# Three-layer compressed interaction network with dense top tower over gathered embeddings

A Trainium2 kernel in raw Bass, and a series of changes to it. Each change is traced through the code, then its result is given.

The kernel takes 512 samples as four chunks of 128, each split into four groups of four tiles of eight samples, with the middle chunks in `Fori` loops. The gpsimd queue gathers embeddings and adds up ScalarE's weighted products; TensorE transposes the embeddings, forms layer one in `c_ps`, layer two in the four banks of `y_ps`, and layer three and the top tower in `m_ps`. ScalarE and VectorE empty PSUM, split values into high and low `F32R` parts, and weight the layer-two results by embedding values. While one group runs through its 40 slots, the products, transposes and layer one of the next group are interleaved with it, and the sync queue spreads `xhl` into the two halves of `xd`. Explicit semaphores, with counts computed from chunk, group, tile and slot, order every exchange between engines.

## The inputs

The reference program's inputs, by name, type and shape:

~~~text
dense_ctx: float32 [512, 16]
ids: int32 [512, 39]
tbl_0: float32 [12500, 16]
tbl_1: float32 [125000, 16]
tbl_2: float32 [125000, 16]
tbl_3: float32 [125000, 16]
tbl_4: float32 [1250, 16]
tbl_5: float32 [12500, 16]
tbl_6: float32 [12500, 16]
tbl_7: float32 [12500, 16]
tbl_8: float32 [1250, 16]
tbl_9: float32 [125000, 16]
tbl_10: float32 [1000, 16]
tbl_11: float32 [1250, 16]
tbl_12: float32 [1250, 16]
tbl_13: float32 [12500, 16]
tbl_14: float32 [12500, 16]
tbl_15: float32 [1250, 16]
tbl_16: float32 [12500, 16]
tbl_17: float32 [1000, 16]
tbl_18: float32 [1000, 16]
tbl_19: float32 [125000, 16]
tbl_20: float32 [1250, 16]
tbl_21: float32 [12500, 16]
tbl_22: float32 [12500, 16]
tbl_23: float32 [12500, 16]
tbl_24: float32 [1250, 16]
tbl_25: float32 [12500, 16]
tbl_26: float32 [1000, 16]
tbl_27: float32 [1000, 16]
tbl_28: float32 [1000, 16]
tbl_29: float32 [12500, 16]
tbl_30: float32 [1000, 16]
tbl_31: float32 [1250, 16]
tbl_32: float32 [1250, 16]
tbl_33: float32 [125000, 16]
tbl_34: float32 [1000, 16]
tbl_35: float32 [1000, 16]
tbl_36: float32 [1250, 16]
tbl_37: float32 [125000, 16]
tbl_38: float32 [1250, 16]
W_top1: float32 [400, 512]
b_top1: float32 [512]
W_top2: float32 [512, 256]
b_top2: float32 [256]
W_top3: float32 [256, 1]
L0_rec_f0: float32 [1521, 128]
L0_rec_f1: float32 [4992, 128]
L0_rec_f2: float32 [4992, 128]
~~~

## The kernel

This version passes the check below.

~~~python
from contextlib import ExitStack
import concourse.bass as bass
from concourse import mybir
F32 = mybir.dt.float32
F32R = mybir.dt.float32r
I32 = mybir.dt.int32
ALU = mybir.AluOpType
ACT = mybir.ActivationFunctionType
AX_X = mybir.AxisListType.X
P = 128
NF = 39
D = 16
M = 128
NB = 512
NCHUNK = NB // P
GROUPS = 4
TILES = 4
BT = P // D
BG = BT * TILES
COLS = BG * D
TPC = GROUPS * TILES
HALF = TILES // 2
NK = NF // 2 + 1
KB = 3
NPROD = -(-NK // KB)
PAIRS = NK * NF
ZB = -(-PAIRS // P)
REST = PAIRS - P * (ZB - 1)
R_HH, R_LH, R_HL = 0, 32, 64
XW = NF + NK - 1
FB = 4
KIND = "ADADADADAD"
NBANK = len(KIND)
SLOTS = TILES * NBANK
WIDTH = [min(FB, NF - FB * j) for j in range(NBANK)]
YB = 4
STT = sum(w for w, k in zip(WIDTH, KIND) if k == "D")
MUL = sum(w for w, k in zip(WIDTH, KIND) if k == "A")
NA = KIND.count("A")
ADDS = NA
STEP = 3
PROD_Q = 3
PROD_Q3 = 7
TRANS_LAG = 4
HIGH_LAG = 0
LOW_LAG = 1
T1 = 1
T1_READ = 0
T2_SLOT = 5
T2_READ = 0
CUR_LAG = 0
CLOW_LAG = 0
FIN = 3
CH = 6
CL = 6
GR = 0
def prod0(q):
    return PROD_Q3 if q == GROUPS - 1 else PROD_Q
def trans0(q):
    return prod0(q) + STEP + TRANS_LAG
L1_LAG = 5
def cur_slot(q):
    return trans0(q) + STEP * (ZB - 1) + L1_LAG + CUR_LAG
GRAM = 9
GATHER_TILES = 11
H1, H2 = 512, 256
N1, N2 = H1 // P, H2 // P
ND = 16
def stt_count(tile, j):
    return tile * STT + sum(w for w, k in zip(WIDTH[:j + 1], KIND) if k == "D")
def mul_count(tile, j):
    return tile * MUL + sum(w for w, k in zip(WIDTH[:j + 1], KIND) if k == "A")
def krows(k):
    return min(P, PAIRS - P * k)
def build(nc, dense_ctx, ids, tables, w_top1, b_top1, w_top2, b_top2, w_top3, f0, f1, f2,
          identity, out):
    with ExitStack() as ctx:
        def sb(name, shape, dt=F32):
            return ctx.enter_context(nc.sbuf_tensor(name, shape, dt))
        def psum(name, shape):
            return ctx.enter_context(nc.psum_tensor(name, shape, F32))
        def sem(name):
            return ctx.enter_context(nc.semaphore(name))
        ident = sb("ident", [P, P])
        ids_sb = sb("ids_sb", [P, NF], I32)
        xg = sb("xg", [P, NF, D])
        xt = sb("xt", [NF, P * D])
        xs = sb("xs", [P, GROUPS, TILES, XW])
        xhl = sb("xhl", [P, GROUPS, TILES, 2, NF + 1], F32R)
        zp = sb("zp", [P, TILES, PAIRS])
        z_hi = sb("z_hi", [P, 3, COLS], F32R)
        z_lo = sb("z_lo", [P, 3, COLS], F32R)
        z_rest = sb("z_rest", [P, COLS], F32R)
        wr = sb("wr", [P, M], F32R)
        ws_hi = sb("ws_hi", [P, ZB, M], F32R)
        ws_lo = sb("ws_lo", [P, ZB, M], F32R)
        w1_hi = sb("w1_hi", [P, NF * M], F32R)
        w1_lo = sb("w1_lo", [P, NF * M], F32R)
        w2 = sb("w2", [P, NF, M])
        c_hi = sb("c_hi", [P, 2, COLS], F32R)
        c_lo = sb("c_lo", [P, 2, COLS], F32R)
        scaled = sb("scaled", [P, 2, NA, FB * M])
        wa, wb, ws = (scaled[:].rearrange("p u a m -> p (u a m)")[:, i * ZB * M:(i + 1) * ZB * M]
                      .rearrange("p (k m) -> p k m", m=M) for i in range(3))
        psumg = sb("psumg", [P, 2, FB * M])
        part = sb("part", [P, 2, 4, M])
        half = sb("half", [P, 2, 2, M])
        cur2 = sb("cur2", [P, 2, M])
        cur2_hi = sb("cur2_hi", [P, 2, M], F32R)
        cur2_lo = sb("cur2_lo", [P, 2, M], F32R)
        xd = sb("xd", [P, 2, HALF, BT, 2, NF + 1], F32R)
        gs = sb("gs", [P, NF + 1, P])
        w1 = gs[:, 0:NF, :].rearrange("p f m -> p (f m)")
        z1 = sb("z1", [P, P])
        z1m = sb("z1m", [P, P])
        z2m = sb("z2m", [P, P])
        z3m = sb("z3m", [P, P])
        wt1 = sb("wt1", [P, 3, H1])
        wt1d = sb("wt1d", [ND, H1])
        wt2 = sb("wt2", [P, N1, H2])
        wt3 = sb("wt3", [P, N2])
        b1 = sb("b1", [P, N1])
        b2 = sb("b2", [P, N2])
        dn = sb("dn", [P, NCHUNK, ND])
        dnt = sb("dnt", [ND, NB])
        h1s = sb("h1s", [P, N1, P])
        h2s = sb("h2s", [P, N2, P])
        ysb = sb("ysb", [1, NB])
        y_ps = psum("y_ps", [P, YB, FB * M])
        t_ps = psum("t_ps", [P, 2, COLS])
        c_ps = psum("c_ps", [P, COLS])
        m_ps = psum("m_ps", [P, COLS])
        ident_in = sem("ident_in")
        pairs_in = sem("pairs_in")
        pairs_zero = sem("pairs_zero")
        w1_in = sem("w1_in")
        w2_in = sem("w2_in")
        top_in = sem("top_in")
        dense_in = sem("dense_in")
        ids_in = sem("ids_in")
        gathered = sem("gathered")
        zeros_set = sem("zeros_set")
        ws_sum = sem("ws_sum")
        ws_high = sem("ws_high")
        ws_low = sem("ws_low")
        w1_high = sem("w1_high")
        w1_low = sem("w1_low")
        turned = sem("turned")
        turned_out = sem("turned_out")
        multiplied = sem("multiplied")
        z_turned = sem("z_turned")
        z_high = sem("z_high")
        z_low = sem("z_low")
        l1_step = sem("l1_step")
        c_high = sem("c_high")
        c_low = sem("c_low")
        z1_sum = sem("z1_sum")
        z1_kept = sem("z1_kept")
        y_ready = sem("y_ready")
        stt_done = sem("stt_done")
        mul_done = sem("mul_done")
        add_done = sem("add_done")
        half_done = sem("half_done")
        cur2_ready = sem("cur2_ready")
        cur2_high = sem("cur2_high")
        cur2_low = sem("cur2_low")
        x_low = sem("x_low")
        xd_zero = sem("xd_zero")
        xd_ready = [sem("xd_first"), sem("xd_second")]
        gram_ready = sem("gram_ready")
        gram_out = sem("gram_out")
        z2_kept = sem("z2_kept")
        tail_ready = sem("tail_ready")
        tail_out = sem("tail_out")
        y_out = sem("y_out")
        def wait(eng, s, n):
            if not isinstance(n, int) or n > 0:
                eng.wait_ge(s, n)
        def turn1_count(chunk, piece):
            return chunk * 8 + 1 + piece + 1
        def turn2_count(chunk, q):
            return chunk * 8 + 5 + q + 1
        out_rows = out.rearrange("b o -> o b")
        def pair_loads():
            def run(to, k, lo, hi, first):
                while lo < hi:
                    kb, row = divmod(k * NF + lo, P)
                    n = min(hi - lo, P - row)
                    yield (to[row:row + n, kb, :], f0[first:first + (n - 1) * (NF + 1) + 1:NF + 1, :])
                    lo, first = lo + n, first + n * (NF + 1)
            for k in range(NK):
                for lo, hi in ((0, NF - k), (NF - k, NF)):
                    g = (lo + k) % NF
                    if lo < hi:
                        yield from run(wa, k, lo, hi, lo * NF + g)
                        if k:
                            yield from run(wb, k, lo, hi, g * NF + lo)
        pair_list = list(pair_loads())
        block = ctx.enter_context(nc.Block())
        @block.sync
        def _(sp):
            def spread(c, h):
                q, t = divmod(h * HALF, TILES)
                if isinstance(c, int) and c == 0 and h < 2:
                    sp.wait_ge(x_low, 1)
                wait(sp, gram_ready, c * TPC + HALF * (h - 1))
                for b in range(BT):
                    rows = slice(b * D, (b + 1) * D)
                    sp.dma_start(xd[rows, h % 2, :, b, :, :].bitcast(F32),
                                 xhl[rows, q, t:t + HALF, :, :].bitcast(F32)).then_inc(xd_ready[h % 2], 16)
            sp.dma_start(ids_sb[:], ids[0:P]).then_inc(ids_in, 16)
            sp.dma_start(ident[:], identity).then_inc(ident_in, 16)
            sp.dma_start(gs[:, 0:NF, :],
                         f1.rearrange("(f g) m -> g f m", g=P)).then_inc(w1_in, 16)
            sp.dma_start(dn[:], dense_ctx.rearrange("(c p) n -> p c n", p=P)).then_inc(dense_in, 16)
            sp.wait_ge(pairs_zero, 1)
            for to, of in pair_list:
                sp.dma_start(to, of).then_inc(pairs_in, 16)
            sp.dma_start(w2[:], f2.rearrange("(f g) m -> g f m", g=P)).then_inc(w2_in, 16)
            sp.dma_start(wt1[:], w_top1[0:3 * M, :].rearrange("(k p) n -> p k n", p=P)).then_inc(top_in, 16)
            sp.dma_start(wt1d[:], w_top1[3 * M:3 * M + ND, :]).then_inc(top_in, 16)
            sp.dma_start(wt2[:], w_top2.rearrange("(k p) n -> p k n", p=P)).then_inc(top_in, 16)
            sp.dma_start(wt3[:], w_top3).then_inc(top_in, 16)
            sp.dma_start(b1[:], b_top1).then_inc(top_in, 16)
            sp.dma_start(b2[:], b_top2).then_inc(top_in, 16)
            sp.wait_ge(xd_zero, 1)
            def chunk(c):
                for h in range(GROUPS * TILES // HALF):
                    spread(c, h)
            chunk(0)
            with sp.Fori(1, NCHUNK) as c:
                chunk(c)
            sp.wait_ge(y_out, 16 * NCHUNK)
        @block.gpsimd
        def _(pool):
            def gather(feats):
                for f in feats:
                    nc.gpsimd.indirect_dma_start(
                        xg[:, f, :], None, tables[f],
                        bass.IndirectOffsetOnAxis(ap=ids_sb[:, f:f + 1], axis=0)).then_inc(gathered, 16)
            nc.gpsimd.memset(wb, 0.0).then_inc(pairs_zero, 1)
            nc.gpsimd.memset(xhl[:, :, :, 0, NF:].bitcast(F32), 1.0)
            nc.gpsimd.memset(xhl[:, :, :, 1, NF:].bitcast(F32), 0.0)
            nc.gpsimd.memset(z_rest[:].bitcast(F32), 0.0)
            nc.gpsimd.memset(wr[:].bitcast(F32), 0.0).then_inc(zeros_set, 1)
            pool.wait_ge(ids_in, 16)
            gather(range(NF))
            def chunk(c, first=False, last=False):
                for q in range(GROUPS):
                    for t in range(TILES):
                        tile = c * TPC + q * TILES + t
                        u = t % 2
                        for a in range(1, NA):
                            pool.wait_ge(mul_done, tile * MUL + FB * (a + 1))
                            wait(pool, add_done, tile * ADDS + a - 1)
                            prev = scaled[:, u, 0, :] if a == 1 else psumg[:, (a - 1) % 2, :]
                            nc.gpsimd.tensor_tensor(psumg[:, a % 2, :], prev, scaled[:, u, a, :],
                                                    ALU.add).then_inc(add_done, 1)
                        pool.wait_ge(add_done, tile * ADDS + ADDS - 1)
                        wait(pool, cur2_ready, tile - 1)
                        if q == 0 and t == 0 and not last:
                            pool.wait_ge(ids_in, 16 * (c + 2))
                            pool.wait_ge(turned, turn1_count(c, 3))
                        g = psumg[:, (NA - 1) % 2, :].rearrange("p (h m) -> p h m", m=2 * M)
                        nc.gpsimd.tensor_tensor(
                            part[:, u, 2:4, :].rearrange("p h m -> p (h m)"),
                            g[:, 0, :], g[:, 1, :], ALU.add).then_inc(add_done, 1)
                        n = q * TILES + t
                        if n < GATHER_TILES and not last:
                            gather(range(NF * n // GATHER_TILES, NF * (n + 1) // GATHER_TILES))
            chunk(0, first=True)
            with pool.Fori(1, NCHUNK - 1) as c:
                chunk(c)
            chunk(NCHUNK - 1, last=True)
        @block.scalar
        def _(act):
            def turned_dense():
                act.wait_ge(turned, 1)
                nc.scalar.copy(dnt[:], t_ps[0:ND, 0, :]).then_inc(turned_out, 1)
            def turn1_out(chunk, piece, bank):
                act.wait_ge(turned, turn1_count(chunk, piece))
                to = xt[:].rearrange("f (b d) -> f d b", d=D)[:, 4 * piece:4 * piece + 4, :]
                nc.scalar.copy(to, t_ps[0:NF, bank, :].rearrange("f (d b) -> f d b", b=P)
                               ).then_inc(turned_out, 1)
            def turn2_out(chunk, q, bank):
                act.wait_ge(turned, turn2_count(chunk, q))
                of = t_ps[:, bank, 0:TILES * NF].rearrange("p (t f) -> p t f", f=NF)
                nc.scalar.copy(xs[:, q, :, 0:NF], of)
                nc.scalar.copy(xs[:, q, :, NF:XW], of[:, :, 0:XW - NF])
                nc.scalar.copy(xhl[:, q, :, 0, 0:NF], of).then_inc(turned_out, 1)
            def z_high_out(g, k, bank):
                act.wait_ge(z_turned, g * ZB + k + 1)
                wait(act, l1_step, g * ZB + k - 2 if 3 <= k < ZB - 1 else g * ZB)
                of = t_ps[0:krows(k), bank, :]
                if k < ZB - 1:
                    nc.scalar.copy(z_hi[:, k % 3, :], of).then_inc(z_high, 1)
                else:
                    nc.scalar.copy(z_rest[R_LH:R_LH + REST, :], of)
                    nc.scalar.copy(z_rest[R_HH:R_HH + REST, :], of).then_inc(z_high, 1)
            def c_high_out(g, u):
                act.wait_ge(l1_step, (g + 1) * ZB)
                nc.scalar.copy(c_hi[:, u, :], c_ps[:]).then_inc(c_high, 1)
            def cur2_high_out(tile, u):
                act.wait_ge(cur2_ready, tile + 1)
                wait(act, gram_ready, tile - 1)
                nc.scalar.copy(cur2_hi[:, u, :], cur2[:, u, :]).then_inc(cur2_high, 1)
            def keep_z1(c):
                act.wait_ge(z1_sum, GROUPS * (c + 1))
                nc.scalar.copy(z1m[:], z1[:]).then_inc(z1_kept, 1)
            def gram_read(tile, b0):
                act.wait_ge(gram_ready, tile + 1)
                nc.scalar.copy(gs[:, :, b0:b0 + BT],
                               m_ps[:, 0:BT * (NF + 1)].rearrange("p (b f) -> p f b", f=NF + 1)
                               ).then_inc(gram_out, 1)
            def keep_z2(c):
                act.wait_ge(gram_out, TPC * (c + 1))
                nc.scalar.copy(z2m[:], gs[:, NF, :]).then_inc(z2_kept, 1)
            def z3_out(c):
                act.wait_ge(tail_ready, 4 * c + 1)
                nc.scalar.copy(z3m[:], m_ps[:, 0:P]).then_inc(tail_out, 1)
            def h1_out(c):
                act.wait_ge(tail_ready, 4 * c + 2)
                for n in range(N1):
                    last = nc.scalar.activation(h1s[:, n, :], m_ps[:, n * P:(n + 1) * P], ACT.Relu,
                                                bias=b1[:, n:n + 1])
                last.then_inc(tail_out, 1)
            def h2_out(c):
                act.wait_ge(tail_ready, 4 * c + 3)
                for n in range(N2):
                    last = nc.scalar.activation(h2s[:, n, :], m_ps[:, n * P:(n + 1) * P], ACT.Relu,
                                                bias=b2[:, n:n + 1])
                last.then_inc(tail_out, 1)
            def y_read(c):
                act.wait_ge(tail_ready, 4 * c + 4)
                nc.scalar.copy(ysb[:, bass.ds(c * P, P)], m_ps[0:1, 0:P]).then_inc(tail_out, 1)
            def send(c):
                act.wait_ge(tail_out, 4 * c + 4)
                act.dma_start(out_rows[:, bass.ds(c * P, P)], ysb[:, bass.ds(c * P, P)]).then_inc(y_out, 16)
            def load_ids(c):
                act.dma_start(ids_sb[:], ids[bass.ds(c * P, P)]).then_inc(ids_in, 16)
            def multiply(tile, q, t, j):
                a = KIND[:j].count("A")
                act.wait_ge(y_ready, tile * NBANK + j + 1)
                wait(act, add_done, (tile - 2) * ADDS + max(a, 1))
                for i in range(FB):
                    f = FB * j + i
                    nc.scalar.activation(
                        scaled[:, t % 2, a, i * M:(i + 1) * M],
                        y_ps[:, (t * NBANK + j) % YB, i * M:(i + 1) * M], ACT.Copy,
                        scale=xs[:, q, t, f:f + 1]).then_inc(mul_done, 1)
            turned_dense()
            act.wait_ge(w1_in, 16)
            nc.scalar.copy(w1_hi[:], w1).then_inc(w1_high, 1)
            act.wait_ge(ws_sum, 1)
            act.wait_ge(zeros_set, 1)
            for k in range(ZB - 1):
                nc.scalar.copy(ws_hi[:, k, :], ws[:, k, :])
            for row in (R_HH, R_HL):
                last = nc.scalar.copy(wr[row:row + REST, :], ws[0:REST, ZB - 1, :])
            last.then_inc(ws_high, 1)
            for piece in range(4):
                turn1_out(0, piece, (1 + piece) % 2)
            turn2_out(0, 0, 5 % 2)
            for k in range(ZB):
                z_high_out(0, k, (6 + k) % 2)
            c_high_out(0, 0)
            act.wait_ge(top_in, 96)
            def chunk(c, first=False, last=False):
                bank = 13
                for q in range(GROUPS):
                    prep = not (last and q == GROUPS - 1)
                    g1 = c * GROUPS + q + 1
                    for s in range(SLOTS):
                        t, j = divmod(s, NBANK)
                        tile = c * TPC + q * TILES + t
                        if q == 0 and s == 0 and not last:
                            load_ids(c + 1)
                        if q == GROUPS - 1 and s == 0:
                            keep_z1(c)
                        if KIND[j] == "A":
                            multiply(tile, q, t, j)
                        if j == GR and not (first and q == 0 and t < 2):
                            gram_read(tile - 2, (q * BG + (t - 2) * BT) % P)
                        if prep:
                            if q < 3 and s == T2_READ:
                                turn2_out(c, q + 1, bank % 2)
                                bank += 1
                            if q == 3 and s - T1_READ in range(0, 4 * T1, T1):
                                turn1_out(c + 1, (s - T1_READ) // T1, bank % 2)
                                bank += 1
                            if q == 3 and s == T2_SLOT + T2_READ:
                                turn2_out(c + 1, 0, bank % 2)
                                bank += 1
                            k, r = divmod(s - trans0(q) - HIGH_LAG, STEP)
                            if r == 0 and 0 <= k < ZB:
                                z_high_out(g1, k, bank % 2)
                                bank += 1
                            if s == cur_slot(q):
                                c_high_out(g1, (q + 1) % 2)
                        if j == CH and not (first and q == 0 and t == 0):
                            cur2_high_out(tile - 1, (t + 1) % 2)
                        if not first:
                            if q == 0 and s == NBANK:
                                keep_z2(c - 1)
                            if q == 0 and s == 18:
                                z3_out(c - 1)
                            if q == 0 and s == 26:
                                h1_out(c - 1)
                            if q == 0 and s == 35:
                                h2_out(c - 1)
                            if q == 1 and s == 3:
                                y_read(c - 1)
                                send(c - 1)
            chunk(0, first=True)
            with act.Fori(1, NCHUNK - 1) as c:
                chunk(c)
            c = NCHUNK - 1
            chunk(c, last=True)
            cur2_high_out(NCHUNK * TPC - 1, 1)
            gram_read(NCHUNK * TPC - 2, P - 2 * BT)
            gram_read(NCHUNK * TPC - 1, P - BT)
            keep_z2(c)
            z3_out(c)
            h1_out(c)
            h2_out(c)
            y_read(c)
            send(c)
        @block.vector
        def _(dve):
            def products(g, k, q):
                if k == 0:
                    dve.wait_ge(turned_out, turn2_count(*q))
                    nc.vector.tensor_tensor(xhl[:, q[1], :, 1, 0:NF], xs[:, q[1], :, 0:NF],
                                            xhl[:, q[1], :, 0, 0:NF].bitcast(F32),
                                            ALU.subtract).then_inc(x_low, 1)
                    wait(dve, z_turned, g * ZB)
                nk = min(KB, NK - KB * k)
                w = xs[:, q[1], :, KB * k:KB * k + nk + NF - 1]
                ahead = bass.AP(tensor=w.tensor, offset=w.offset,
                                ap=[w.ap[0], w.ap[1], [1, nk], [1, NF]])
                of = xs[:, q[1], :, 0:NF].unsqueeze(2).to_broadcast([P, TILES, nk, NF])
                to = zp[:, :, KB * NF * k:KB * NF * k + nk * NF].rearrange("p t (k f) -> p t k f", f=NF)
                nc.vector.tensor_tensor(to, of, ahead, ALU.mult).then_inc(multiplied, 1)
            def z_low_out(g, k, bank):
                dve.wait_ge(z_high, g * ZB + k + 1)
                r = krows(k)
                high, low = z_hi[:, k % 3, :], z_lo[:, k % 3, :]
                if k == ZB - 1:
                    high, low = z_rest[R_HH:R_HH + REST, :], z_rest[R_HL:R_HL + REST, :]
                nc.vector.tensor_tensor(low, t_ps[0:r, bank, :], high.bitcast(F32),
                                        ALU.subtract).then_inc(z_low, 1)
            def c_low_out(g, u):
                dve.wait_ge(c_high, g + 1)
                nc.vector.tensor_tensor(c_lo[:, u, :], c_ps[:], c_hi[:, u, :].bitcast(F32),
                                        ALU.subtract).then_inc(c_low, 1)
            def z1_out(g, q, kept):
                dve.wait_ge(l1_step, (g + 1) * ZB)
                wait(dve, z1_kept, kept)
                nc.vector.tensor_reduce(z1[:, q * BG:(q + 1) * BG],
                                        c_ps[:].rearrange("m (b d) -> m b d", d=D), AX_X,
                                        ALU.add).then_inc(z1_sum, 1)
            def accumulate(tile, q, t, j):
                dve.wait_ge(y_ready, tile * NBANK + j + 1)
                done = stt_count(0, j) - WIDTH[j]
                for i in range(WIDTH[j]):
                    n = done + i
                    f = FB * j + i
                    y = y_ps[:, (t * NBANK + j) % YB, i * M:(i + 1) * M]
                    to = part[:, t % 2, n % 2, :]
                    x = xs[:, q, t, f:f + 1]
                    if n < 2:
                        wait(dve, half_done, tile - 1)
                        nc.vector.tensor_scalar(to, y, x, None, ALU.mult).then_inc(stt_done, 1)
                    else:
                        dve.wait_ge(stt_done, tile * STT + n - 1)
                        nc.vector.scalar_tensor_tensor(out=to, in0=y, scalar=x, in1=to, op0=ALU.mult,
                                                       op1=ALU.add).then_inc(stt_done, 1)
            def finish(tile, u):
                dve.wait_ge(stt_done, (tile + 1) * STT)
                dve.wait_ge(add_done, (tile + 1) * ADDS)
                nc.vector.tensor_tensor(half[:, u, :, :], part[:, u, 0:2, :], part[:, u, 2:4, :],
                                        ALU.add).then_inc(half_done, 1)
                dve.wait_ge(half_done, tile + 1)
                wait(dve, gram_ready, tile - 1)
                nc.vector.tensor_tensor(cur2[:, u, :], half[:, u, 0, :], half[:, u, 1, :],
                                        ALU.add).then_inc(cur2_ready, 1)
            def cur2_low_out(tile, u):
                dve.wait_ge(cur2_high, tile + 1)
                nc.vector.tensor_tensor(cur2_lo[:, u, :], cur2[:, u, :], cur2_hi[:, u, :].bitcast(F32),
                                        ALU.subtract).then_inc(cur2_low, 1)
            nc.vector.memset(xd[:].bitcast(F32), 0.0).then_inc(xd_zero, 1)
            dve.wait_ge(w1_high, 1)
            nc.vector.tensor_tensor(w1_lo[:], w1, w1_hi[:].bitcast(F32), ALU.subtract).then_inc(w1_low, 1)
            dve.wait_ge(pairs_in, 16 * len(pair_list))
            for k in range(ZB):
                last = nc.vector.tensor_tensor(ws[0:krows(k), k, :], wa[0:krows(k), k, :],
                                               wb[0:krows(k), k, :], ALU.add)
            last.then_inc(ws_sum, 1)
            dve.wait_ge(ws_high, 1)
            for k in range(ZB - 1):
                nc.vector.tensor_tensor(ws_lo[:, k, :], ws[:, k, :], ws_hi[:, k, :].bitcast(F32),
                                        ALU.subtract)
            nc.vector.tensor_tensor(wr[R_LH:R_LH + REST, :], ws[0:REST, ZB - 1, :],
                                    wr[R_HH:R_HH + REST, :].bitcast(F32), ALU.subtract).then_inc(ws_low, 1)
            for k in range(2):
                products(0, k, (0, 0))
            for k in range(ZB):
                if k + 2 < NPROD:
                    products(0, k + 2, (0, 0))
                z_low_out(0, k, (6 + k) % 2)
            c_low_out(0, 0)
            z1_out(0, 0, 0)
            def chunk(c, first=False, last=False):
                bank = 13
                for q in range(GROUPS):
                    prep = not (last and q == GROUPS - 1)
                    g1 = c * GROUPS + q + 1
                    nxt = (c, q + 1) if q < 3 else (c + 1, 0)
                    if prep:
                        bank += 5 if q == 3 else 1
                    for s in range(SLOTS):
                        t, j = divmod(s, NBANK)
                        tile = c * TPC + q * TILES + t
                        if KIND[j] == "D":
                            accumulate(tile, q, t, j)
                        if prep:
                            k, r = divmod(s - prod0(q), STEP)
                            if r == 0 and 0 <= k < NPROD:
                                products(g1, k, nxt)
                            k, r = divmod(s - trans0(q) - LOW_LAG, STEP)
                            if r == 0 and 0 <= k < ZB:
                                z_low_out(g1, k, bank % 2)
                                bank += 1
                            if s == cur_slot(q) + CLOW_LAG:
                                c_low_out(g1, (q + 1) % 2)
                            if s == cur_slot(q) + CLOW_LAG + 1:
                                z1_out(g1, nxt[1], c + 1 if q == 3 else (c if not first else 0))
                        if j == FIN and not (first and q == 0 and t == 0):
                            finish(tile - 1, (t + 1) % 2)
                        if j == CL and not (first and q == 0 and t == 0):
                            cur2_low_out(tile - 1, (t + 1) % 2)
            chunk(0, first=True)
            with dve.Fori(1, NCHUNK - 1) as c:
                chunk(c)
            chunk(NCHUNK - 1, last=True)
            finish(NCHUNK * TPC - 1, 1)
            cur2_low_out(NCHUNK * TPC - 1, 1)
        @block.tensor
        def _(pe):
            def bank_free(g, k):
                if k < 0:
                    g, k = g - 1, k + ZB
                wait(pe, z_low, g * ZB + k + 1)
            def turn_dense():
                pe.wait_ge(dense_in, 16)
                pe.wait_ge(ident_in, 16)
                for c in range(NCHUNK):
                    last = nc.tensor.transpose(t_ps[0:ND, 0, c * P:(c + 1) * P], dn[:, c, :], ident[:])
                last.then_inc(turned, 1)
            def turn1_waits(chunk, piece, g):
                if piece == 0:
                    pe.wait_ge(gathered, 16 * NF * (chunk + 1))
                if piece < 2:
                    bank_free(g, piece - 2)
                else:
                    pe.wait_ge(turned_out, turn1_count(chunk, piece - 2))
            def turn2_waits(chunk, q, g):
                pe.wait_ge(turned_out, turn1_count(chunk, 3))
                bank_free(g, -2)
            def turn1(piece, bank):
                for i in range(4):
                    d = 4 * piece + i
                    last = nc.tensor.transpose(t_ps[0:NF, bank, i * P:(i + 1) * P], xg[:, :, d], ident[:])
                last.then_inc(turned, 1)
            def turn2(q, bank):
                for t in range(TILES):
                    a = (q * TILES + t) * P
                    last = nc.tensor.transpose(t_ps[:, bank, t * NF:(t + 1) * NF], xt[:, a:a + P],
                                               ident[0:NF, 0:NF])
                last.then_inc(turned, 1)
            def z_turn(g, k, bank, after):
                pe.wait_ge(multiplied, g * NPROD + min(k + 2, NPROD))
                after()
                r = krows(k)
                for t in range(TILES):
                    last = nc.tensor.transpose(t_ps[0:r, bank, t * P:(t + 1) * P], zp[:, t, P * k:P * k + r],
                                               ident[:])
                last.then_inc(z_turned, 1)
            def layer1(g, k):
                if k == 0:
                    wait(pe, z1_sum, g)
                    wait(pe, c_low, g)
                pe.wait_ge(z_high, g * ZB + k + 1)
                if k == ZB - 1:
                    pe.wait_ge(z_low, g * ZB + k + 1)
                    n = R_HL + REST
                    nc.tensor.matmul(c_ps[:], wr[0:n, :], z_rest[0:n, :], start=False,
                                     stop=True).then_inc(l1_step, 1)
                    return
                nc.tensor.matmul(c_ps[:], ws_hi[:, k, :], z_hi[:, k % 3, :], start=(k == 0), stop=False)
                nc.tensor.matmul(c_ps[:], ws_lo[:, k, :], z_hi[:, k % 3, :], start=False, stop=False)
                pe.wait_ge(z_low, g * ZB + k + 1)
                nc.tensor.matmul(c_ps[:], ws_hi[:, k, :], z_lo[:, k % 3, :], start=False,
                                 stop=False).then_inc(l1_step, 1)
            def layer2(tile, q, t, j, g, others=lambda: None):
                u = q % 2
                if t == 0 and j == 0:
                    pe.wait_ge(c_high, g)
                    pe.wait_ge(c_low, g)
                pj, pt = j - YB, tile
                if pj < 0:
                    pj, pt = pj + NBANK, tile - 1
                if KIND[pj] == "D":
                    wait(pe, stt_done, stt_count(pt, pj))
                else:
                    wait(pe, mul_done, mul_count(pt, pj))
                n = WIDTH[j] * M
                w = slice(FB * j * M, FB * j * M + n)
                to = y_ps[:, (t * NBANK + j) % YB, 0:n]
                hi = c_hi[:, u, t * P:(t + 1) * P]
                lo = c_lo[:, u, t * P:(t + 1) * P]
                nc.tensor.matmul(to, hi, w1_hi[:, w], start=True, stop=False)
                nc.tensor.matmul(to, hi, w1_lo[:, w], start=False, stop=False)
                others()
                nc.tensor.matmul(to, lo, w1_hi[:, w], start=False, stop=True).then_inc(y_ready, 1)
            def gram(tile, groups, n, tails):
                wait(pe, gram_out, tile)
                if tails is not None:
                    pe.wait_ge(tail_out, tails)
                pe.wait_ge(xd_ready[n // HALF % 2], 16 * BT * groups)
                pe.wait_ge(cur2_high, tile + 1)
                to = m_ps[:, 0:BT * (NF + 1)].rearrange("p (b f) -> p b f", f=NF + 1)
                u = n % 2
                x_hi, x_lo = (xd[:, n // HALF % 2, n % HALF, :, i, :] for i in range(2))
                nc.tensor.matmul(to, cur2_hi[:, u, :], x_hi, start=True, stop=False)
                nc.tensor.matmul(to, cur2_hi[:, u, :], x_lo, start=False, stop=False)
                pe.wait_ge(cur2_low, tile + 1)
                nc.tensor.matmul(to, cur2_lo[:, u, :], x_hi, start=False, stop=True
                                 ).then_inc(gram_ready, 1)
            def layer3(c, lo, hi):
                if lo == 0:
                    pe.wait_ge(gram_out, TPC * (c + 1))
                for f in range(lo, min(hi, NF)):
                    last = nc.tensor.matmul(m_ps[:, 0:P], w2[:, f, :], gs[:, f, :], start=(f == 0),
                                            stop=(f == NF - 1))
                if hi >= NF:
                    last.then_inc(tail_ready, 1)
            def tower1(c, grams, n):
                if n == 0:
                    pe.wait_ge(gram_out, grams)
                    pe.wait_ge(tail_out, 4 * c + 1)
                    pe.wait_ge(z1_kept, c + 1)
                    pe.wait_ge(z2_kept, c + 1)
                to = m_ps[:, n * P:(n + 1) * P]
                w = slice(n * P, (n + 1) * P)
                for k, z in enumerate((z1m, z2m, z3m)):
                    nc.tensor.matmul(to, wt1[:, k, w], z[:], start=(n == 0 and k == 0), stop=False,
                                     skip_group_check=True)
                d = bass.ds(c * P, P)
                last = nc.tensor.matmul(to, wt1d[:, w], dnt[:, d], start=False, stop=(n == N1 - 1),
                                        skip_group_check=True)
                if n == N1 - 1:
                    last.then_inc(tail_ready, 1)
            def tower2(c, grams, n):
                if n == 0:
                    pe.wait_ge(gram_out, grams)
                    pe.wait_ge(tail_out, 4 * c + 2)
                for k in range(N1):
                    last = nc.tensor.matmul(m_ps[:, n * P:(n + 1) * P], wt2[:, k, n * P:(n + 1) * P],
                                            h1s[:, k, :], start=(n == 0 and k == 0),
                                            stop=(n == N2 - 1 and k == N1 - 1), skip_group_check=True)
                if n == N2 - 1:
                    last.then_inc(tail_ready, 1)
            def tower3(c, grams):
                pe.wait_ge(gram_out, grams)
                pe.wait_ge(tail_out, 4 * c + 3)
                for k in range(N2):
                    last = nc.tensor.matmul(m_ps[0:1, 0:P], wt3[:, k:k + 1], h2s[:, k, :],
                                            start=(k == 0), stop=(k == N2 - 1))
                last.then_inc(tail_ready, 1)
            turn_dense()
            for piece in range(4):
                turn1_waits(0, piece, 0)
                if piece == 1:
                    pe.wait_ge(turned_out, 1)
                turn1(piece, (1 + piece) % 2)
            turn2_waits(0, 0, 0)
            turn2(0, 1)
            pe.wait_ge(ws_low, 1)
            for k in range(ZB):
                z_turn(0, k, (6 + k) % 2,
                       (lambda: None) if k == 0 else (lambda: pe.wait_ge(turned_out, turn2_count(0, 0)))
                       if k == 1 else (lambda: bank_free(0, k - 2)))
                if k:
                    layer1(0, k - 1)
            layer1(0, ZB - 1)
            pe.wait_ge(w1_low, 1)
            pe.wait_ge(top_in, 96)
            pe.wait_ge(w2_in, 16)
            def chunk(c, first=False, last=False):
                bank = 13
                for q in range(GROUPS):
                    prep = not (last and q == GROUPS - 1)
                    g1 = c * GROUPS + q + 1
                    for s in range(SLOTS):
                        t, j = divmod(s, NBANK)
                        tile = c * TPC + q * TILES + t
                        def others():
                            if prep and q < 3 and s == 0:
                                turn2_waits(c, q + 1, g1)
                            if prep and q == 3 and s in range(0, 4 * T1, T1):
                                turn1_waits(c + 1, s // T1, g1)
                            if prep and q == 3 and s == T2_SLOT:
                                turn2_waits(c + 1, 0, g1)
                        layer2(tile, q, t, j, g1, others)
                        if prep:
                            if q < 3 and s == 0:
                                turn2(q + 1, bank % 2)
                                bank += 1
                            if q == 3 and s in range(0, 4 * T1, T1):
                                turn1(s // T1, bank % 2)
                                bank += 1
                            if q == 3 and s == T2_SLOT:
                                turn2(0, bank % 2)
                                bank += 1
                            k, r = divmod(s - trans0(q), STEP)
                            if r == 0 and 0 <= k < ZB:
                                def after():
                                    if k >= 2:
                                        bank_free(g1, k - 2)
                                    elif q == 3:
                                        pe.wait_ge(turned_out, turn2_count(c + 1, 0))
                                    else:
                                        pe.wait_ge(turned_out, turn2_count(c, q + 1))
                                        bank_free(g1, -1)
                                z_turn(g1, k, bank % 2, after)
                                bank += 1
                            k, r = divmod(s - trans0(q) - L1_LAG, STEP)
                            if r == 0 and 0 <= k < ZB:
                                layer1(g1, k)
                        if j == GRAM and not (first and q == 0 and t == 0):
                            between = not first and 1 <= q * TILES + t <= 4
                            n = q * TILES + t - 1
                            gram(tile - 1, c * GROUPS + n // TILES + 1, n % TPC,
                                 4 * (c - 1) + n + 1 if between else None)
                        if not first:
                            if q == 0 and 11 <= s <= 17:
                                layer3(c - 1, 6 * (s - 11), 6 * (s - 10))
                            if q == 0 and 21 <= s < 21 + N1:
                                tower1(c - 1, TPC * c + 1, s - 21)
                            if q == 0 and 32 <= s < 32 + N2:
                                tower2(c - 1, TPC * c + 2, s - 32)
                            if q == 1 and s == 1:
                                tower3(c - 1, TPC * c + 3)
            chunk(0, first=True)
            with pe.Fori(1, NCHUNK - 1) as c:
                chunk(c)
            c = NCHUNK - 1
            chunk(c, last=True)
            n = NCHUNK * TPC
            gram(n - 1, n // TILES, TPC - 1, None)
            layer3(c, 0, NF)
            for i in range(N1):
                tower1(c, n, i)
            for i in range(N2):
                tower2(c, n, i)
            tower3(c, n)
def kernel(**inputs):
    import numpy as _np
    import concourse.bacc as _bacc
    from concourse import mybir as _mybir
    from concourse.bass_utils import run_bass_kernel_spmd as _run
    nc = _bacc.Bacc("TRN2", target_bir_lowering=False, num_devices=1)
    arrays = {}
    def given(name, a):
        a = _np.ascontiguousarray(a)
        arrays[f"in_{name}_dram"] = a
        return nc.dram_tensor(f"in_{name}_dram", a.shape, _mybir.dt.from_np(a.dtype), kind="ExternalInput").ap()
    identity = _np.eye(P, dtype=_np.float32)
    args = [given(n, inputs[n]) for n in ("dense_ctx", "ids")]
    args.append([given(f"tbl_{f}", inputs[f"tbl_{f}"]) for f in range(NF)])
    args += [given("W_top1", inputs["W_top1"]),
             given("b_top1", _np.asarray(inputs["b_top1"]).reshape(N1, P).T),
             given("W_top2", inputs["W_top2"]),
             given("b_top2", _np.asarray(inputs["b_top2"]).reshape(N2, P).T),
             given("W_top3", _np.asarray(inputs["W_top3"]).reshape(N2, P).T)]
    args += [given(n, inputs[n]) for n in ("L0_rec_f0", "L0_rec_f1", "L0_rec_f2")]
    args += [given("identity", identity)]
    out = nc.dram_tensor("out_0_dram", (NB, 1), _mybir.dt.float32, kind="ExternalOutput").ap()
    build(nc, *args, out)
    r = _run(nc, [arrays], core_ids=[0])
    return r.results[0]["out_0_dram"]
~~~

## The check

Each version is built for the chip and then run in the instruction-level simulator with its race detector on. The run must end, and the outputs must be finite and agree with the reference within bounds. A version can fail by a data race (a PSUM bank conflict among them), a semaphore race, a deadlock, NaN or inf, wrong values, a read of memory that it has not written, or a refusal by the build. The simulator fills memory that was never written with NaN and refuses most reads of bytes that still belong to an earlier tile.

## Change 1, to the kernel above

~~~diff
--- before.py
+++ after.py
@@ -166,7 +166,7 @@
         cur2_low = sem("cur2_low")
         x_low = sem("x_low")
         xd_zero = sem("xd_zero")
-        xd_ready = [sem("xd_first"), sem("xd_second")]
+        xd_ready = sem("xd_ready")
         gram_ready = sem("gram_ready")
         gram_out = sem("gram_out")
         z2_kept = sem("z2_kept")
@@ -180,6 +180,7 @@
             return chunk * 8 + 1 + piece + 1
         def turn2_count(chunk, q):
             return chunk * 8 + 5 + q + 1
+        ids_rows = ids
         out_rows = out.rearrange("b o -> o b")
         def pair_loads():
             def run(to, k, lo, hi, first):
@@ -199,16 +200,20 @@
         block = ctx.enter_context(nc.Block())
         @block.sync
         def _(sp):
+            def load_ids(chunk):
+                sp.dma_start(ids_sb[:], ids_rows[bass.ds(chunk * P, P)]).then_inc(ids_in, 16)
+            def send(chunk):
+                sp.wait_ge(tail_out, 4 * chunk + 4)
+                sp.dma_start(out_rows[:, bass.ds(chunk * P, P)], ysb[:, bass.ds(chunk * P, P)]).then_inc(y_out, 16)
             def spread(c, h):
                 q, t = divmod(h * HALF, TILES)
-                if isinstance(c, int) and c == 0 and h < 2:
-                    sp.wait_ge(x_low, 1)
+                sp.wait_ge(x_low, c * GROUPS + q + 1)
                 wait(sp, gram_ready, c * TPC + HALF * (h - 1))
                 for b in range(BT):
                     rows = slice(b * D, (b + 1) * D)
-                    sp.dma_start(xd[rows, h % 2, :, b, :, :].bitcast(F32),
-                                 xhl[rows, q, t:t + HALF, :, :].bitcast(F32)).then_inc(xd_ready[h % 2], 16)
-            sp.dma_start(ids_sb[:], ids[0:P]).then_inc(ids_in, 16)
+                    sp.dma_start(xd[rows, h % 2, :, b, :, :],
+                                 xhl[rows, q, t:t + HALF, :, :]).then_inc(xd_ready, 16)
+            load_ids(0)
             sp.dma_start(ident[:], identity).then_inc(ident_in, 16)
             sp.dma_start(gs[:, 0:NF, :],
                          f1.rearrange("(f g) m -> g f m", g=P)).then_inc(w1_in, 16)
@@ -224,12 +229,19 @@
             sp.dma_start(b1[:], b_top1).then_inc(top_in, 16)
             sp.dma_start(b2[:], b_top2).then_inc(top_in, 16)
             sp.wait_ge(xd_zero, 1)
-            def chunk(c):
+            def chunk(c, first=False, last=False):
+                if not last:
+                    sp.wait_ge(gathered, 16 * NF * (c + 1))
+                    load_ids(c + 1)
                 for h in range(GROUPS * TILES // HALF):
                     spread(c, h)
-            chunk(0)
-            with sp.Fori(1, NCHUNK) as c:
+                    if h == 5 and not first:
+                        send(c - 1)
+            chunk(0, first=True)
+            with sp.Fori(1, NCHUNK - 1) as c:
                 chunk(c)
+            chunk(NCHUNK - 1, last=True)
+            send(NCHUNK - 1)
             sp.wait_ge(y_out, 16 * NCHUNK)
         @block.gpsimd
         def _(pool):
@@ -333,11 +345,6 @@
             def y_read(c):
                 act.wait_ge(tail_ready, 4 * c + 4)
                 nc.scalar.copy(ysb[:, bass.ds(c * P, P)], m_ps[0:1, 0:P]).then_inc(tail_out, 1)
-            def send(c):
-                act.wait_ge(tail_out, 4 * c + 4)
-                act.dma_start(out_rows[:, bass.ds(c * P, P)], ysb[:, bass.ds(c * P, P)]).then_inc(y_out, 16)
-            def load_ids(c):
-                act.dma_start(ids_sb[:], ids[bass.ds(c * P, P)]).then_inc(ids_in, 16)
             def multiply(tile, q, t, j):
                 a = KIND[:j].count("A")
                 act.wait_ge(y_ready, tile * NBANK + j + 1)
@@ -373,8 +380,6 @@
                     for s in range(SLOTS):
                         t, j = divmod(s, NBANK)
                         tile = c * TPC + q * TILES + t
-                        if q == 0 and s == 0 and not last:
-                            load_ids(c + 1)
                         if q == GROUPS - 1 and s == 0:
                             keep_z1(c)
                         if KIND[j] == "A":
@@ -410,7 +415,6 @@
                                 h2_out(c - 1)
                             if q == 1 and s == 3:
                                 y_read(c - 1)
-                                send(c - 1)
             chunk(0, first=True)
             with act.Fori(1, NCHUNK - 1) as c:
                 chunk(c)
@@ -424,7 +428,6 @@
             h1_out(c)
             h2_out(c)
             y_read(c)
-            send(c)
         @block.vector
         def _(dve):
             def products(g, k, q):
@@ -623,11 +626,11 @@
                 nc.tensor.matmul(to, hi, w1_lo[:, w], start=False, stop=False)
                 others()
                 nc.tensor.matmul(to, lo, w1_hi[:, w], start=False, stop=True).then_inc(y_ready, 1)
-            def gram(tile, groups, n, tails):
+            def gram(tile, halves, n, tails):
                 wait(pe, gram_out, tile)
                 if tails is not None:
                     pe.wait_ge(tail_out, tails)
-                pe.wait_ge(xd_ready[n // HALF % 2], 16 * BT * groups)
+                pe.wait_ge(xd_ready, 16 * BT * halves)
                 pe.wait_ge(cur2_high, tile + 1)
                 to = m_ps[:, 0:BT * (NF + 1)].rearrange("p (b f) -> p b f", f=NF + 1)
                 u = n % 2
@@ -741,7 +744,7 @@
                         if j == GRAM and not (first and q == 0 and t == 0):
                             between = not first and 1 <= q * TILES + t <= 4
                             n = q * TILES + t - 1
-                            gram(tile - 1, c * GROUPS + n // TILES + 1, n % TPC,
+                            gram(tile - 1, c * TPC // HALF + n // HALF + 1, n % TPC,
                                  4 * (c - 1) + n + 1 if between else None)
                         if not first:
                             if q == 0 and 11 <= s <= 17:
@@ -758,7 +761,7 @@
             c = NCHUNK - 1
             chunk(c, last=True)
             n = NCHUNK * TPC
-            gram(n - 1, n // TILES, TPC - 1, None)
+            gram(n - 1, n // HALF, TPC - 1, None)
             layer3(c, 0, NF)
             for i in range(N1):
                 tower1(c, n, i)
~~~

The change moves `load_ids` and `send` to the sync queue, waits on `x_low` before every spread, replaces the two `xd_ready` semaphores with one, and drops the `bitcast(F32)` on the spread DMAs. Two things are to be checked: whether one `xd_ready` count proves that the half `gram` reads has landed, and whether a sync-queue DMA may take `xhl` and `xd` as `F32R` operands.

`spread` issues `BT` = 8 DMAs of +16, so one half adds 128. In chunk 0, for `h` of 0 and 1, the `x_low` wait is 1 in both cases, and the `gram_ready` targets are -2 and 0, which `wait` skips. Sixteen DMAs on one `xd_ready` can therefore be in flight together while the first `gram` waits for 128. Increments of half 1 count towards that 128 like those of half 0, so the count does not prove that half 0 has landed. This fault is a semaphore race, and it can only show once the program runs.

`xhl` and `xd` are both allocated as `F32R`, and without `.bitcast(F32)` the spread copies float32r to float32r. The Trainium skill, in "DMA: Bandwidth & Descriptors", says that a float32r source is read as float32, so a float32r destination always makes the transfer a cast; casts belong to GpSimd's software path, and this is enforced at build time.

`sp.dma_start(xd[rows, h % 2, :, b, :, :],` is issued from the sync queue. Tracing `@block.sync` meets it at the first half, so the build refuses the kernel before the semaphore fault can matter.

Verdict: the build refuses it.

Result: the version was refused by the build.

~~~text
ValueError: only gpsimd can initiate dmas that cast (dtypes that differ, or float32r to float32r), but attempted to cast in_=AP(tensor=SBTensorHandle(name='xhl', shape=VecI64([128, 4, 4, 2, 40]), dtype=dt.float32r, base_partition=0, manual_sbuf_range=None, manual_base_name=None, donated_from=None), offset=0, ap=[[1280, 16], [80, 2], [40, 2], [1, 40]], const_val=None, runtime_checks=(), dep_tracking_offset=None) to out=AP(tensor=SBTensorHandle(name='xd', shape=VecI64([128, 2, 2, 8, 2, 40]), dtype=dt.float32r, base_partition=0, manual_sbuf_range=None, manual_base_name=None, donated_from=None), offset=0, ap=[[2560, 16], [640, 2], [40, 2], [1, 40]], const_val=None, runtime_checks=(), dep_tracking_offset=None)
  line 201, in build: @block.sync
  line 240, in _: chunk(0, first=True)
  line 237, in chunk: spread(c, h)
[cut]
~~~

## Change 2, to the kernel above

~~~diff
--- before.py
+++ after.py
@@ -741,7 +741,7 @@
                         if j == GRAM and not (first and q == 0 and t == 0):
                             between = not first and 1 <= q * TILES + t <= 4
                             n = q * TILES + t - 1
-                            gram(tile - 1, c * GROUPS + n // TILES + 1, n % TPC,
+                            gram(tile - 1, c * TPC // HALF + n // HALF + 1, n % TPC,
                                  4 * (c - 1) + n + 1 if between else None)
                         if not first:
                             if q == 0 and 11 <= s <= 17:
@@ -758,7 +758,7 @@
             c = NCHUNK - 1
             chunk(c, last=True)
             n = NCHUNK * TPC
-            gram(n - 1, n // TILES, TPC - 1, None)
+            gram(n - 1, n // HALF, TPC - 1, None)
             layer3(c, 0, NF)
             for i in range(N1):
                 tower1(c, n, i)
~~~

The change passes `gram` a count of halves instead of groups, in the chunk loop and in the final call, and leaves the `xd_ready` pair and `spread` as they are. Two things are to be checked: whether each semaphore in `xd_ready` reaches the count that `gram` waits for, and whether `spread`, which waits on `gram_ready`, can keep advancing alongside those waits.

`spread` increments `xd_ready[h % 2]`, 8 DMAs of 16 per half. Each semaphore therefore gains 128 for every second half: `xd_ready[1]` stands at 128 after `h = 1` and reaches 256 only after `h = 3`. `gram` still selects `xd_ready[n // HALF % 2]`, but now multiplies 16 * `BT` by a count of all halves. Tiles 0 and 1 have count 1 and wait for 128 on `xd_ready[0]`, which `h = 0` supplies. Tile 2 has count 2 and waits for 256 on `xd_ready[1]`, although its own data is complete at 128.

Now the sync queue. It issues `h = 0` and `h = 1` without a `gram_ready` wait, and `h = 2` once `gram_ready` is 2, after tiles 0 and 1. Before `h = 3` it waits for `gram_ready` at 2 * (3 - 1) = 4, which needs `gram` of tiles 2 and 3.

The circle closes. TensorE holds `gram` of tile 2 until `xd_ready[1]` is 256; the missing 128 come from `h = 3`; `h = 3` needs `gram_ready` 4; `gram_ready` stays at 2 because TensorE is held. ScalarE and VectorE then run dry waiting for further `y_ready` counts from TensorE, and the gpsimd queue for ScalarE's `mul_done`.

Verdict: it deadlocks.

Result: the version deadlocked.

~~~text
DeadlockException: Deadlock detected!
simulate(): machine quiescent with 5 timeline(s) still parked — deadlock:
  Core 0: PE waits for SP, SP waits for PE.
  The program has branches, so an instruction said to be still to come may never run.
  Core 0: PE is stuck at I-8499 (EventSemaphore, just before kernel.py:635): xd_second (Sem137) is 128 and must be >= 256. SP I-182 (DMACopy, kernel.py:209) would add 16, but SP is stuck at it; 55 more instructions would add to it.
  Core 0: SP is stuck at I-182 (DMACopy, kernel.py:209): gram_ready (Sem138) is 2 and must be >= 4. PE I-8503 (Matmult, kernel.py:638) would add 1, but comes 3 instructions after I-8499, where PE is stuck; 45 more instructions would add to it.
[cut]
~~~

## Change 3, to the kernel above

~~~diff
--- before.py
+++ after.py
@@ -23,6 +23,7 @@
 NK = NF // 2 + 1
 KB = 3
 NPROD = -(-NK // KB)
+START = 3
 PAIRS = NK * NF
 ZB = -(-PAIRS // P)
 REST = PAIRS - P * (ZB - 1)
@@ -39,8 +40,8 @@
 NA = KIND.count("A")
 ADDS = NA
 STEP = 3
-PROD_Q = 3
-PROD_Q3 = 7
+PROD_Q = 5
+PROD_Q3 = 5
 TRANS_LAG = 4
 HIGH_LAG = 0
 LOW_LAG = 1
~~~

The change sets both `PROD_Q` and `PROD_Q3` to 5, which shifts the slots of `products` and the steps derived from them, and adds a constant `START` that nothing reads. Two things are to be checked: whether `products` in the last group can get its `turned_out` count when it shares slot 5 with `turn2`, and whether every shifted step fits within `SLOTS` with the engines agreeing on `t_ps` banks.

In the last group, VectorE's slot 5 runs `accumulate` and then `products` with `k = 0`, which waits for `turned_out` at `turn2_count(c + 1, 0)`. TensorE's slot 5 runs `layer2` and then `turn2`; its waits need VectorE only up to slot 1 (`stt_done`) and ScalarE up to slot 3 (the `turn1_out` calls). ScalarE's slot 5 is a "D" slot, so it goes to `turn2_out` and supplies the count. None of these needs VectorE beyond slot 5, so the wait is met. In the other groups `turn2` and `turn2_out` stand at slot 0.

`trans0` becomes 12 and `cur_slot` 35. `products` take slots 5 to 23, `z_turn` and `z_high_out` 12 to 30, `z_low_out` 13 to 31, `layer1` 17 to 35, and `z1_out` 36, all below `SLOTS` = 40. `z_high_out` at block 3, slot 21, needs `layer1` block 0 from slot 17, and `z_turn` at block `k` needs product batch `k + 1`, four slots earlier (block 6 needs only batch 6).

Banks agree: TensorE and ScalarE count turns in slots 0 to 5 and blocks from 12, while VectorE adds 1 or 5 and then counts blocks. A chunk uses 36 banks, an even number.

Verdict: it passes the check.

Result: the version passed the check.
